# A change to a kernel

A Trainium2 kernel in Tile. Each change is traced through the code before it is run; then its result is given, and at the end why.

## The inputs

From the reference program:

~~~python
kernel_name = 'mk_macaron_d1_jaxref_r8_9a9d88'
~~~

The reference program's inputs, by name, type and shape:

~~~text
L0_attn_X: float32 [16, 256, 256]
L0_attn_Wq: float32 [256, 512]
L0_attn_Wk: float32 [256, 256]
L0_attn_Wv: float32 [256, 256]
L0_attn_Wo: float32 [512, 256]
L0_ffn_w_norm: float32 [256]
L0_ffn_w_router: float32 [256, 32]
L0_ffn_w_gate: float32 [32, 256, 176]
L0_ffn_w_up: float32 [32, 256, 176]
L0_ffn_w_down: float32 [32, 176, 256]
L0_ffn_sw_gate: float32 [256, 704]
L0_ffn_sw_up: float32 [256, 704]
L0_ffn_sw_down: float32 [704, 256]
L0_ffn_w_shared_gate: float32 [256, 1]
~~~

## The kernel

This version passes the check below.

~~~python
from contextlib import ExitStack
import numpy as np
import concourse.bass as bass
import concourse.tile as tile
from concourse import mybir
from concourse._compat import with_exitstack
F32 = mybir.dt.float32
BF16 = mybir.dt.bfloat16
I32 = mybir.dt.int32
AF = mybir.ActivationFunctionType
ALU = mybir.AluOpType
AX = mybir.AxisListType
PSUM = bass.MemoryType.PSUM
DRAM = bass.MemoryType.DRAM
P = 128
NB, T, C = 16, 256, 256
NTOK = NB * T
NT = NTOK // P
GT = 4
NG = NT // GT
GW = GT * P
NH, NKV, HD = 16, 8, 32
E, TOPK, F = 32, 4, 176
FR = 64
FE = F - FR
FS = 704
FC = [(0, 128), (128, 128), (256, 128), (384, 128), (512, 128), (640, FR)]
CAP = 128
LN_EPS = 1e-5
RMS_EPS = 1e-6
SOFTCAP = 50.0
QK_SCALE = 256.0 ** -0.5
TINY = float(np.finfo(np.float32).tiny)
XW = C + E
ET = mybir.EngineType
ROUTE_FILL, SLOT_FILL, FIRST_FILL, EXPERT_FILL, SUM_FILL, PROJECT_FILL = 3.0, 1.7, 6.0, (2.05, 2.3), 17.0, 1.5
LAST_FILL = 8.0
MASK_FILL, ROW_FILL = 4.0, 3.2
WARM = (9, 3)
AHEAD = 3
SPARE, FIRST_SPARE, LAST_SPARE = 4.0, 2.6, 6.0
_COLS = {}
_n = 0
for _name, _w in [("ident", P), ("cos", T), ("sin", T), ("triu", P), ("iota", CAP),
                  ("ustrict", P), ("last", P), ("block", P // NT), ("slot", 1), ("spare", 1), ("base", 1)]:
    _COLS[_name] = (_n, _w)
    _n += _w
NCONST = _n
def _constants():
    k = np.zeros((P, NCONST), np.float32)
    def put(name, value):
        o, w = _COLS[name]
        k[: value.shape[0], o : o + w] = value
    put("ident", np.eye(P))
    inv = (1.0 / np.float32(10000.0) ** (np.arange(0, HD, 2).astype(np.float32) / np.float32(HD))).astype(np.float32)
    freqs = np.arange(T, dtype=np.float32)[:, None] * inv[None, :]
    emb = np.concatenate([freqs, freqs], -1)
    put("cos", np.tile(np.cos(emb).T, (P // HD, 1)))
    sign = np.where(np.arange(HD) < HD // 2, -1.0, 1.0)
    put("sin", np.tile(np.sin(emb).T * sign[:, None], (P // HD, 1)))
    put("triu", np.triu(np.ones((P, P))))
    put("iota", np.tile(np.arange(CAP) + 0.5, (P, 1)))
    p = np.arange(P)[:, None]
    blocks = np.kron(np.eye(P // NT), np.ones((NT, NT)))
    put("ustrict", blocks * np.triu(np.ones((P, P)), 1))
    put("last", np.tile(p % NT == NT - 1, (1, P)))
    put("block", p // NT == np.arange(P // NT))
    put("slot", p + 0.5)
    put("spare", p + NTOK - P)
    put("base", p % NT * P)
    return k
@with_exitstack
def macaron_kernel(ctx: ExitStack, tc: tile.TileContext, X, Wq, Wk, Wv, Wo, w_norm, w_router, w_gate, w_up,
                   w_down, sw_gate, sw_up, sw_down, w_shared_gate, consts, out):
    nc = tc.nc
    xf = X.rearrange("b t c -> (b t) c")
    of = out.rearrange("b t c -> (b t) c")
    ctx.enter_context(tc.manual_schedule(engines={ET.PE}))
    cpool = ctx.enter_context(tc.tile_pool(name="consts", bufs=1))
    dram = ctx.enter_context(tc.tile_pool(name="dram", bufs=1, space=DRAM))
    stat = ctx.enter_context(tc.tile_pool(name="stat", bufs=3))
    rows = ctx.enter_context(tc.tile_pool(name="rows", bufs=2))
    big = ctx.enter_context(tc.tile_pool(name="big", bufs=2, space=PSUM))
    ps1 = ctx.enter_context(tc.tile_pool(name="ps1", bufs=2, space=PSUM))
    kc = cpool.tile([P, NCONST], F32, name="kc")
    x = cpool.tile([P, NT, C], F32, name="x")
    def load_x(g, parts=1):
        for i in range(g * GT, (g + 1) * GT, GT // parts):
            j = i + GT // parts
            nc.sync.dma_start(x[:, i:j, :], xf[i * P : j * P, :].rearrange("(t p) c -> p t c", p=P))
    load_x(0, 2)
    nc.sync.dma_start(kc[:, 0:P], consts[:, 0:P])
    def const(name, parts=P):
        o, w = _COLS[name]
        return kc[:parts, o : o + w]
    ident = const("ident")
    cosb = const("cos").unsqueeze(1).to_broadcast([P, 2, T])
    sinb = const("sin").unsqueeze(1).to_broadcast([P, 2, T])
    slot = const("slot")
    zero = cpool.tile([P, XW], F32, name="zero")
    nc.gpsimd.memset(zero, 0.0)
    power = cpool.tile([P, GT], F32, name="power")
    nc.gpsimd.memset(power, -0.5)
    wnorm = cpool.tile([P, 2], F32, name="wnorm")
    nc.sync.dma_start(wnorm, w_norm.rearrange("(c p) -> p c", p=P))
    wr = cpool.tile([P, 2, E + 1], F32, name="wr")
    nc.sync.dma_start(wr[:, :, 0:E], w_router.rearrange("(c p) e -> p c e", p=P))
    nc.sync.dma_start(wr[:, :, E : E + 1], w_shared_gate.rearrange("(c p) e -> p c e", p=P))
    sw = cpool.tile([P, 2, 2 * FS], F32, name="sw")
    swv = [w.rearrange("(c p) f -> p c f", p=P) for w in (sw_gate, sw_up)]
    f0 = FC[-1][0]
    for s in range(2):
        nc.sync.dma_start(sw[:, :, s * f0 : (s + 1) * f0], swv[s][:, :, 0:f0])
        nc.sync.dma_start(sw[:, :, 2 * f0 + s * FR : 2 * f0 + (s + 1) * FR], swv[s][:, :, f0:FS])
    load_x(1)
    swd = cpool.tile([P, len(FC), C], F32, name="swd")
    nc.sync.dma_start(swd[:, 0:5, :], sw_down[0:640, :].rearrange("(c p) d -> p c d", p=P))
    nc.gpsimd.memset(swd[FR:P, 5, :], 0.0)
    nc.sync.dma_start(swd[0:FR, 5, :], sw_down[640:FS, :])
    for g in range(2, NG):
        load_x(g)
    nc.sync.dma_start(kc[:, P:], consts[:, P:])
    triu = cpool.tile([P, P], BF16, name="triu")
    nc.vector.tensor_copy(triu, const("triu"))
    wq = cpool.tile([P, 2, 2, 2, P], F32, name="wq")
    wk = cpool.tile([P, 2, C], F32, name="wk")
    wv = cpool.tile([P, 2, C], F32, name="wv")
    wo = cpool.tile([P, 2, 2, C], F32, name="wo")
    def load_attention():
        for c in range(2):
            for m in range(2):
                for s in range(2):
                    tc.keep_in_program_order(nc.sync.dma_start(
                        wq[:, c, m, s].rearrange("p (i d) -> p i d", d=HD),
                        Wq[c * P : (c + 1) * P, m * 256 : (m + 1) * 256]
                        .rearrange("p (i s d) -> p s i d", s=2, d=HD)[:, s],
                    ))
        for w, given in ((wk, Wk), (wv, Wv)):
            tc.keep_in_program_order(nc.sync.dma_start(w, given.rearrange("(c p) d -> p c d", p=P)))
        for m in range(2):
            for i in range(4):
                tc.keep_in_program_order(nc.sync.dma_start(
                    wo[HD * i : HD * (i + 1), m],
                    Wo.rearrange("(m i s d) c -> m i d s c", m=2, i=4, s=2)[m, i],
                ))
    ones = cpool.tile([P, HD], F32, name="ones")
    nc.gpsimd.memset(ones, 1.0)
    def warm(count):
        pw = ps1.tile([P, C], F32, tag="aux", name="pw")
        for _ in range(count):
            nc.tensor.matmul(pw, lhsT=zero[:, 0:P], rhs=zero[:, 0:C], start=True, stop=True)
    warm(WARM[0])
    xnT = cpool.tile([P, 2, NTOK], F32, name="xnT")
    mask = cpool.tile([P, E, NT], BF16, name="mask")
    gate = cpool.tile([P, NT], F32, name="gate")
    xtab, acc = [], []
    for n in range(2):
        xt_ = dram.tile([NTOK + CAP, XW], F32, name=f"xtab{n}")
        nc.sync.dma_start(xt_[NTOK:, :], zero)
        xtab.append(xt_)
        acc.append(dram.tile([NTOK + CAP, C], F32, name=f"acc{n}"))
    def clear(n):
        r = (NTOK + CAP) // P
        tc.keep_in_program_order(
            nc.sync.dma_start(
                acc[n].rearrange("(p r) d -> p r d", r=r), zero[:, 0:C].unsqueeze(1).to_broadcast([P, r, C])
            )
        )
    def moments(g):
        mv = stat.tile([P, GT, 2], F32, name="mv", bufs=5)
        for t in range(GT):
            st = stat.tile([P, 6], F32, name="st")
            nc.vector.bn_stats(st, x[:, g * GT + t, :])
            nc.vector.bn_aggr(mv[:, t, :], st)
        return mv
    def root(name, mv, scale, add):
        s = stat.tile([P, GT], F32, name=name, bufs=5)
        nc.gpsimd.tensor_scalar(s, mv[:, :, 1], scale, add, ALU.mult, ALU.add)
        nc.gpsimd.tensor_tensor(s, s, power, ALU.pow)
        return s
    def route(n, g, rows):
        mv = moments(g)
        s2 = root("s2", mv, 1.0 + RMS_EPS, RMS_EPS * LN_EPS)
        s1 = root("s1", mv, 1.0, LN_EPS)
        xa = stat.tile([P, GT], F32, name="xa", bufs=5)
        nc.gpsimd.tensor_scalar(xa, s1, 0.5, 1.0, ALU.mult, ALU.add)
        xb = stat.tile([P, GT], F32, name="xb", bufs=5)
        nc.gpsimd.tensor_mul(xb, s1, mv[:, :, 0])
        nc.gpsimd.tensor_scalar_mul(xb, xb, -0.5)
        yield 0.0
        xr = rows.tile([P, GT, XW], F32, name="xr", bufs=2 if n else 3)
        for t in range(GT):
            i = g * GT + t
            nc.vector.tensor_scalar(
                xr[:, t, 0:C], x[:, i, :], mv[:, t, 0:1], s2[:, t : t + 1], ALU.subtract, ALU.mult
            )
        yield 0.0
        def mixed():
            for t in range(GT):
                i = g * GT + t
                nc.scalar.activation(
                    x[:, i, :], x[:, i, :], AF.Identity, bias=xb[:, t : t + 1], scale=xa[:, t : t + 1]
                )
        for h in range(GT // 2):
            pt = ps1.tile([P, 2, 2, P], F32, tag="mm", name="pt")
            for j in range(2):
                t = 2 * h + j
                for c in range(2):
                    nc.tensor.transpose(pt[:, c, j, :], xr[:, t, c * P : (c + 1) * P], ident)
            i0 = (g * GT + 2 * h) * P
            for c in range(2):
                nc.scalar.activation(
                    xnT[:, c, i0 : i0 + 2 * P], pt[:, c].rearrange("p j t -> p (j t)"), AF.Identity,
                    scale=wnorm[:, c : c + 1],
                )
            yield 0.5
            if h == 0:
                if n or g:
                    mixed()
                yield 0.0
        pl = ps1.tile([P, GT, E + 1], F32, tag="mm", name="pl")
        for t in range(GT):
            i = g * GT + t
            for c in range(2):
                nc.tensor.matmul(
                    pl[:, t, :], lhsT=xnT[:, c, i * P : (i + 1) * P], rhs=wr[:, c, :], start=(c == 0), stop=(c == 1)
                )
        lg = stat.tile([P, GT, E + 1], F32, name="lg", bufs=2)
        nc.vector.tensor_copy(lg, pl)
        nc.vector.tensor_copy(gate[:, g * GT : (g + 1) * GT], lg[:, :, E])
        mx = stat.tile([P, GT, 1], F32, name="mx")
        nc.vector.tensor_reduce(mx[:, :, 0], lg[:, :, 0:E], AX.X, ALU.max)
        ex = stat.tile([P, GT, E], F32, name="ex", bufs=2)
        nc.vector.tensor_sub(ex, lg[:, :, 0:E], mx.to_broadcast([P, GT, E]))
        yield 1.9
        nc.scalar.activation(ex, ex, AF.Exp)
        if n == 0 and g == 0:
            mixed()
        yield 0.0
        tot = stat.tile([P, GT, 1], F32, name="tot")
        nc.vector.tensor_reduce(tot[:, :, 0], ex, AX.X, ALU.add)
        nc.vector.reciprocal(tot, tot)
        pr = stat.tile([P, GT, E + 4], F32, name="pr", bufs=1)
        nc.vector.memset(pr[:, :, E : E + 4], -1.0)
        nc.vector.tensor_mul(ex, ex, tot.to_broadcast([P, GT, E]))
        nc.vector.scalar_tensor_tensor(pr[:, :, 0:E], ex, TINY, ex, ALU.is_ge, ALU.mult)
        nc.gpsimd.tensor_copy(xr[:, :, C:XW], pr[:, :, 0:E])
        nc.sync.dma_start(xtab[n][g * GW : (g + 1) * GW, :].rearrange("(t p) c -> p t c", p=P), xr)
        top = stat.tile([P, GT, 8], F32, name="top")
        hit = stat.tile([P, GT, E + 4], F32, name="hit", bufs=1)
        for t in range(GT):
            nc.vector.max(top[:, t, :], pr[:, t, 0:E])
        nc.vector.memset(top[:, :, TOPK:8], -1.0)
        for t in range(GT):
            nc.vector.match_replace(hit[:, t, :], top[:, t, :], pr[:, t, :], 2.0)
        nc.vector.tensor_single_scalar(
            mask[:, :, g * GT : (g + 1) * GT], hit[:, :, 0:E].rearrange("p t e -> p e t"), 1.5, ALU.is_gt
        )
        yield 0.0
    def slots(pool, idx, q):
        EG, NI = 8, P // NT
        NB_ = EG // NI
        iota = const("iota").unsqueeze(1).to_broadcast([P, NB_, CAP])
        block = [slice(NT * i, NT * (i + 1)) for i in range(NI)]
        pc = ps1.tile([P, NB_, P], F32, tag="mm", name="pc")
        for h in range(NB_):
            for i in range(NI):
                nc.tensor.matmul(
                    pc[block[i], h, :], lhsT=mask[:, q * EG + NI * h + i, :], rhs=triu, start=True, stop=True
                )
        cum = pool.tile([P, NB_, P + 1], F32, name="cum")
        nc.scalar.copy(cum[:, :, 0:P], pc)
        nc.vector.tensor_copy(cum[:, :, P : P + 1], const("base").unsqueeze(1).to_broadcast([P, NB_, 1]))
        cnt = pool.tile([P, NB_], F32, name="cnt")
        nc.vector.tensor_copy(cnt, cum[:, :, P - 1])
        yield 0.3
        px = ps1.tile([P, NB_], F32, tag="aux", name="px")
        nc.tensor.matmul(px, lhsT=const("ustrict"), rhs=cnt, start=True, stop=True)
        lo = pool.tile([P, NB_, 1], F32, name="lo")
        nc.vector.tensor_copy(lo[:, :, 0], px)
        hi = pool.tile([P, NB_, 1], F32, name="hi")
        nc.vector.tensor_add(hi[:, :, 0], lo[:, :, 0], cnt)
        hib = pool.tile([P, NB_, NI], F32, name="hib")
        nc.vector.tensor_mul(
            hib, hi.to_broadcast([P, NB_, NI]), const("block").unsqueeze(1).to_broadcast([P, NB_, NI])
        )
        yield 0.2
        pn = ps1.tile([P, EG], F32, tag="aux", name="pn")
        nc.tensor.matmul(pn, lhsT=const("last"), rhs=hib.rearrange("p h i -> p (h i)"), start=True, stop=True)
        empty = pool.tile([P, EG], F32, name="empty")
        nc.vector.tensor_scalar(empty, pn, slot, const("spare"), ALU.is_le, ALU.mult)
        sel = pool.tile([P, NB_, CAP], F32, name="sel")
        nc.vector.tensor_tensor(sel, iota, lo.to_broadcast([P, NB_, CAP]), ALU.is_ge)
        past = pool.tile([P, NB_, CAP], F32, name="past")
        nc.vector.tensor_tensor(past, iota, hi.to_broadcast([P, NB_, CAP]), ALU.is_ge)
        nc.gpsimd.tensor_sub(sel, sel, past)
        nc.vector.tensor_add(cum[:, :, 0:P], cum[:, :, 0:P], lo.to_broadcast([P, NB_, P]))
        yield 0.2
        row = pool.tile([P, NB_, NI], F32, name="row")
        for i0 in range(0, NI, 2):
            pa = [ps1.tile([P, NB_, P + 1], F32, tag="aux", name="pa") for _ in range(2)]
            for h in range(NB_):
                for j in range(2):
                    r = block[i0 + j]
                    nc.tensor.matmul(pa[j][:, h, :], lhsT=sel[r, h, :], rhs=cum[r, h, :], start=True, stop=True)
            for j in range(2):
                at = row[:, :, i0 + j]
                le = pool.tile([P, NB_, P], F32, name="le")
                nc.vector.tensor_single_scalar(le, pa[j][:, :, 0:P], slot, ALU.is_le)
                nc.vector.tensor_reduce(at, le, AX.X, ALU.add)
                nc.vector.tensor_add(at, at, pa[j][:, :, P])
            if i0 + 2 == NI:
                nc.vector.tensor_add(idx[:, q * EG : (q + 1) * EG], row.rearrange("p h i -> p (h i)"), empty)
            yield 0.5
    def shared(pool, g, last):
        sg = stat.tile([P, GT], F32, name="sg")
        nc.scalar.activation(sg, gate[:, g * GT : (g + 1) * GT], AF.Tanh, scale=0.5)
        nc.vector.tensor_scalar(sg, sg, 1.0, 0.125, ALU.add, ALU.mult)
        act = pool.tile([P, len(FC), GW], F32, name="act")
        cols = slice(g * GW, (g + 1) * GW)
        for k, (f0, fw) in enumerate(FC):
            pg = big.tile([P, 2, GW], F32, tag="big", name="pg")
            if fw == P:
                at = [f0, FC[-1][0] + f0]
                b = pg[:, 1, :]
            else:
                at = [2 * f0]
                b = pg[fw : 2 * fw, 0, :]
            for s, w0 in enumerate(at):
                for c in range(2):
                    nc.tensor.matmul(
                        pg[:, s, :], lhsT=sw[:, c, w0 : w0 + P], rhs=xnT[:, c, cols], start=(c == 0), stop=(c == 1)
                    )
            si = act[:fw, k, :]
            nc.scalar.activation(act[:, k, :], pg[:, 0, :], AF.Tanh, scale=0.5)
            nc.vector.scalar_tensor_tensor(si, si, 1.0, pg[:fw, 0, :], ALU.add, ALU.mult)
            nc.vector.tensor_mul(si, si, b)
            yield 1.7 * len(at)
        for t in range(GT):
            i = g * GT + t
            po = ps1.tile([P, C], F32, tag="mm", name="po")
            for k in range(len(FC)):
                nc.tensor.matmul(
                    po, lhsT=act[:, k, t * P : (t + 1) * P], rhs=swd[:, k, :], start=(k == 0),
                    stop=(k == len(FC) - 1),
                )
            nc.vector.scalar_tensor_tensor(x[:, i, :], po, sg[:, t : t + 1], x[:, i, :], ALU.mult, ALU.add)
            last(i)
            yield 2.6
    def expert(pool, n, e, idx, wd):
        xg = pool.tile([P, XW], F32, name="xg", bufs=AHEAD + 3)
        nc.gpsimd.indirect_dma_start(
            out=xg, out_offset=None, in_=xtab[n],
            in_offset=bass.IndirectOffsetOnAxis(ap=idx[:, e : e + 1], axis=0),
            bounds_check=NTOK + CAP - 1, oob_is_err=True,
        )
        yield
        wgu = pool.tile([P, 2, 2 * F], F32, name="wgu", bufs=3)
        for s, w in enumerate((w_gate, w_up)):
            w = w[e].rearrange("(c p) f -> p c f", p=P)
            nc.sync.dma_start(wgu[:, :, s * FE : (s + 1) * FE], w[:, :, 0:FE])
            nc.sync.dma_start(wgu[:, :, 2 * FE + s * FR : 2 * FE + (s + 1) * FR], w[:, :, FE:F])
        nc.sync.dma_start(wd[:, 0], w_down[e, 0:FE, :])
        nc.sync.dma_start(wd[0:FR, 1], w_down[e, FE:F, :])
        pt = ps1.tile([P, 2, P], F32, tag="mm", name="pte")
        for c in range(2):
            nc.tensor.transpose(pt[:, c, :], xg[:, c * P : (c + 1) * P], ident)
        xgT = pool.tile([P, 2, P], F32, name="xgT", bufs=2)
        for c in range(2):
            nc.scalar.activation(xgT[:, c, :], pt[:, c, :], AF.Identity, scale=wnorm[:, c : c + 1])
        yield
        pg = ps1.tile([P, 3, P], F32, tag="aux", name="pge")
        for n_, w0, fw in ((0, 0, FE), (2, 2 * FE, 2 * FR), (1, FE, FE)):
            for c in range(2):
                nc.tensor.matmul(
                    pg[:fw, n_, :], lhsT=wgu[:, c, w0 : w0 + fw], rhs=xgT[:, c, :], start=(c == 0), stop=(c == 1)
                )
        si = pool.tile([FE, 2, P], F32, name="sie", bufs=2)
        a = pg[:FE].rearrange("p n t -> p t n")[:, :, 0:3:2].rearrange("p t n -> p n t")
        nc.scalar.activation(si, a, AF.Tanh, scale=0.5)
        nc.vector.scalar_tensor_tensor(si, si, 1.0, a, ALU.add, ALU.mult)
        nc.vector.tensor_mul(si[:, 0, :], si[:, 0, :], pg[:FE, 1])
        nc.vector.tensor_mul(si[:FR, 1, :], si[:FR, 1, :], pg[FR : 2 * FR, 2])
        yield
        po = ps1.tile([P, C], F32, tag="aux", name="poe")
        for k in range(2):
            nc.tensor.matmul(po, lhsT=si[:, k, :], rhs=wd[:, k, :], start=(k == 0), stop=(k == 1))
        y = pool.tile([P, C], F32, name="y", bufs=4)
        nc.vector.tensor_scalar(y, po, xg[:, C + e : C + e + 1], 0.25, ALU.mult, ALU.mult)
        nc.gpsimd.indirect_dma_start(
            out=acc[n], out_offset=bass.IndirectOffsetOnAxis(ap=idx[:, e : e + 1], axis=0),
            in_=y, in_offset=None, bounds_check=NTOK + CAP - 1, oob_is_err=True, compute_op=ALU.add,
        )
        yield
    def read_sums(pool, n, g, bufs):
        a = pool.tile([P, GT, C], F32, name="a", bufs=bufs)
        nc.sync.dma_start(a, acc[n][g * GW : (g + 1) * GW, :].rearrange("(t p) c -> p t c", p=P))
        return a
    def add_sums(g, a):
        nc.gpsimd.tensor_add(x[:, g * GT : (g + 1) * GT, :], x[:, g * GT : (g + 1) * GT, :], a)
    made = [[] for _ in range(NG)]
    def project(pool, g):
        a = read_sums(pool, 0, g, 1)
        yield 0.0
        add_sums(g, a)
        yield 0.0
        mv = moments(g)
        s1 = root("s1", mv, 1.0, LN_EPS)
        hb = stat.tile([P, GT], F32, name="hb")
        nc.gpsimd.tensor_mul(hb, s1, mv[:, :, 0])
        nc.gpsimd.tensor_scalar_mul(hb, hb, -1.0)
        yield 0.0
        for t in range(GT):
            nc.scalar.activation(
                a[:, t, :], x[:, g * GT + t, :], AF.Identity, bias=hb[:, t : t + 1], scale=s1[:, t : t + 1]
            )
        yield 0.0
        hT = pool.tile([P, 2, GW], F32, name="hT")
        for p in range(GT // 2):
            pt = ps1.tile([P, 2, 2, P], F32, tag="mm", name="pta")
            for j in range(2):
                t = 2 * p + j
                for c in range(2):
                    nc.tensor.transpose(pt[:, c, j, :], a[:, t, c * P : (c + 1) * P], ident)
            nc.scalar.copy(
                hT[:, :, 2 * p * P : 2 * (p + 1) * P].rearrange("p c (j t) -> p c j t", t=P), pt
            )
            yield 0.5
        def turned(dst, weights):
            pq = ps1.tile([P, GW], F32, tag="mm", name="pq")
            for c in range(2):
                nc.tensor.matmul(pq, lhsT=weights[:, c, :], rhs=hT[:, c, :], start=(c == 0), stop=(c == 1))
            qs = pool.tile([P, 2, T], F32, name="qs", bufs=2)
            nc.vector.stream_shuffle(
                qs.rearrange("p b t -> p (b t)"), pq, [(d + HD // 2) % HD for d in range(HD)]
            )
            dst = dst.rearrange("p (b t) -> p b t", t=T)
            nc.vector.tensor_mul(dst, pq.rearrange("p (b t) -> p b t", t=T), cosb)
            nc.gpsimd.tensor_mul(qs, qs, sinb)
            nc.gpsimd.tensor_add(dst, dst, qs)
        qT = pool.tile([P, 2, 2, GW], F32, name="qT", bufs=2)
        kT = pool.tile([P, 2, GW], F32, name="kT", bufs=2)
        made[g] += [qT, kT]
        for m in range(2):
            turned(kT[:, m, :], wk[:, :, m * P : (m + 1) * P])
            yield 1.75
            for s in range(2):
                turned(qT[:, m, s, :], wq[:, :, m, s, :])
                yield 1.75
            if m == 0:
                v = pool.tile([P, GT, NKV, HD], F32, name="v", bufs=2)
                made[g].append(v)
                for p in range(GT // 2):
                    pv = ps1.tile([P, 2, C], F32, tag="mm", name="pv")
                    for j in range(2):
                        t = 2 * p + j
                        for c in range(2):
                            nc.tensor.matmul(
                                pv[:, j, :], lhsT=hT[:, c, t * P : (t + 1) * P], rhs=wv[:, c, :], start=(c == 0),
                                stop=(c == 1),
                            )
                    nc.vector.tensor_copy(
                        v[:, 2 * p : 2 * (p + 1)].rearrange("p j h d -> p j (h d)"), pv
                    )
                    yield 1.75
    def exponentials(dst, sc):
        parts = [dst[:, 2 * h : 2 * h + 2] for h in range(2)]
        flat = [p.rearrange("p i m s t -> p i (m s t)") for p in parts]
        for h in range(2):
            nc.scalar.activation(flat[h], sc[h], AF.Tanh, scale=QK_SCALE / SOFTCAP)
        for h in range(2):
            nc.scalar.activation(flat[h], flat[h], AF.Exp, scale=SOFTCAP)
            diag = parts[h][..., 0:P].rearrange("p i m s t -> p (i m s) t")
            nc.gpsimd.affine_select(
                out=diag, in_=diag, compare_op=ALU.is_ge, fill=0.0,
                base=0, pattern=[[0, diag.shape[1]], [1, P]], channel_multiplier=-1,
            )
    def scores(pool, b, chunks, qT, kT, k0):
        t0, w = b * T, T - k0
        dst = pool.tile([P, 4, len(chunks), 2, w], F32, name=f"p{w}", bufs=3 - len(chunks))
        sc = [big.tile([P, 2, 2 * T], F32, tag="big", name="sc") for _ in range(2)]
        for n_, m in enumerate(chunks):
            for i in range(4):
                r = slice(HD * i, HD * (i + 1))
                nc.tensor.matmul(
                    sc[i // 2][:, i % 2, n_ * 2 * w : (n_ + 1) * 2 * w].rearrange("p (s t) -> p s t", s=2),
                    lhsT=kT[r, m, t0 + k0 : t0 + k0 + P], rhs=qT[r, m, :, t0 + k0 : t0 + T],
                    start=True, stop=True,
                )
        exponentials(dst, sc)
        return [dst[:, :, n_] for n_ in range(len(chunks))]
    def late_sums(pool, pa, pb):
        dst = pool.tile([P, 4, 2, P], F32, name="plate", bufs=1)
        nc.vector.tensor_add(dst, pa[:, :, :, P:T], pb)
        return dst
    def values(pool, u, v, pa, pb, pc, yT):
        _, b, m = u
        y = ps1.tile([P, 2, T], F32, tag="aux", name="y")
        den = ps1.tile([P, 2, T], F32, tag="aux", name="den")
        late = slice(P, T)
        va, vb = [[v[:, 2 * b + j, 4 * m + i, :] for i in range(4)] for j in range(2)]
        products = [
            (y, slice(0, T), va, pa, True, False),
            (y, late, vb, pb, False, True),
        ]
        if pc is None:
            products = [(den, slice(0, T), [ones] * 4, pa, True, False)] + products
            products += [(den, late, [ones] * 4, pb, False, True)]
        else:
            products = [(den, slice(0, P), [ones] * 4, pa[:, :, :, 0:P], True, True)] + products
            products += [(den, late, [ones] * 4, pc, True, True)]
        for dst, at, w, p, start, stop in products:
            for i in range(4):
                nc.tensor.matmul(dst[HD * i : HD * (i + 1), :, at], lhsT=w[i], rhs=p[:, i], start=start, stop=stop)
        dT = pool.tile([P, 2 * T // HD, HD], F32, name="dT")
        nc.vector.transpose(dT.rearrange("p n d -> p (n d)"), den.rearrange("p s t -> p (s t)"))
        rc = stat.tile([P, 2 * T // HD, 1], F32, name="rc")
        nc.vector.reciprocal(rc, dT[:, :, 0:1])
        rb = pool.tile([P, 2 * T // HD, HD], F32, name="rb")
        nc.vector.transpose(rb, rc.to_broadcast([P, 2 * T // HD, HD]))
        nc.vector.tensor_mul(
            yT[:, m].rearrange("p s t -> p (s t)"), y.rearrange("p s t -> p (s t)"),
            rb.rearrange("p n d -> p (n d)"),
        )
    def project_out(g, b, yT):
        for qh in range(2):
            t = g * GT + 2 * b + qh
            po = ps1.tile([P, C], F32, tag="mm", name="poa")
            for c in range(4):
                nc.tensor.matmul(
                    po, lhsT=yT[:, c // 2, c % 2, qh * P : (qh + 1) * P], rhs=wo[:, c // 2, c % 2, :],
                    start=(c == 0), stop=(c == 3),
                )
            nc.vector.tensor_add(x[:, t, :], po, x[:, t, :])
    def advance(work, count=1):
        for _ in range(count if work else 0):
            next(work, None)
    class Fill:
        def __init__(self, pool, last=lambda i: None):
            self.ready = 0
            self.done = 0
            self.left = 0.0
            self.steps = 0
            self.works = [shared(pool, g, last) for g in range(NG)]
        def step(self):
            if self.done >= min(self.ready, NG):
                return None
            cost = next(self.works[self.done], None)
            if cost is None:
                self.done += 1
                self.steps = 0
                return self.step()
            self.steps += 1
            return cost
        def gates(self):
            while self.steps % (len(FC) + GT) < len(FC) and self.step() is not None:
                pass
        def take(self, us):
            self.left += us
            while self.left > 0:
                cost = self.step()
                if cost is None:
                    self.left = 0.0
                    return
                self.left -= cost
        def finish(self, groups):
            while self.done < groups and self.step() is not None:
                pass
    def feed_forward(n, pool, works, fill, routed=None):
        for g, work in works.items():
            later = [works.get(g + d) for d in range(3)]
            next(work)
            if g == 0:
                next(later[1])
            fill.take(ROUTE_FILL)
            advance(work, 2)
            advance(later[1])
            if n == 0 and g == 0:
                warm(WARM[1])
            fill.take(ROUTE_FILL)
            advance(work, 2)
            advance(later[2])
            fill.ready = g + 1
            fill.take(ROUTE_FILL)
            next(work)
        if n == 0:
            routed.close()
            clear(0)
            load_attention()
        idx = pool.tile([P, E], I32, name="idx")
        fill.take(MASK_FILL)
        with tc.tile_pool(name=f"slots{n}", bufs=4, side="right", reuse_waits="tile") as sp:
            works = [slots(sp, idx, q) for q in range(E // 8)]
            for step in range(5):
                for w in works:
                    next(w)
                    fill.take(SLOT_FILL if step < 3 else ROW_FILL)
        fill.take(FIRST_FILL)
        wds = [pool.tile([FE, 2, C], F32, name=f"wd{i}") for i in range(3)]
        for wd in wds:
            nc.gpsimd.memset(wd[FR:FE, 1, :], 0.0)
        steps = [expert(pool, n, e, idx, wds[e % 3]) for e in range(E)]
        for e in range(AHEAD):
            next(steps[e])
        with tc.manual_schedule(engines={ET.Pool}):
            for e in range(E + 2):
                if e + AHEAD < E:
                    next(steps[e + AHEAD])
                for late in range(3):
                    if 0 <= e - late < E:
                        next(steps[e - late], None)
                fill.take(EXPERT_FILL[n])
    sh = ctx.enter_context(tc.tile_pool(name="shared", bufs=1))
    fill = Fill(sh)
    proj = ExitStack()
    with tc.tile_pool(name="ffn0", bufs=1) as pool:
        rows0 = ExitStack()
        xrows = rows0.enter_context(tc.tile_pool(name="rows0", bufs=3, side="right"))
        first = {g: route(0, g, xrows) for g in range(NG)}
        advance(first[0], 2)
        feed_forward(0, pool, first, fill, rows0)
        clear(1)
        ordered = ExitStack()
        ordered.enter_context(tc.manual_schedule(engines={ET.DVE, ET.Activation, ET.Pool}))
        pp = proj.enter_context(tc.tile_pool(name="proj", bufs=1, side="right", reuse_waits="tile"))
        projects = {0: project(pp, 0)}
        next(projects[0])
        fill.take(SUM_FILL)
        advance(projects[0], 2)
        fill.take(FIRST_FILL)
        next(projects[0])
        fill.take(PROJECT_FILL)
        advance(projects[0], 2)
        fill.finish(2)
        projects[1] = project(pp, 1)
        for k in range(8):
            advance(projects[1], k in (0, 2, 4, 6))
            advance(projects[0])
            fill.take(PROJECT_FILL if k < 6 else 0.0)
        advance(projects[1], 2)
        projects[2] = project(pp, 2)
        next(projects[2])
    def store(i, tiles=1):
        nc.sync.dma_start(
            of[i * P : (i + tiles) * P, :].rearrange("(t p) c -> p t c", p=P), x[:, i : i + tiles, :]
        )
    sums, late = {}, []
    def end(i, engine=nc.vector):
        if i // GT in sums:
            engine.tensor_add(x[:, i, :], x[:, i, :], sums[i // GT][:, i % GT, :])
            store(i)
        else:
            late.append(i)
    fill2 = Fill(sh, end)
    with tc.tile_pool(name="attn", bufs=1, reuse_waits="tile") as pool:
        early, later, routing = {}, {}, {}
        def spare_time(us):
            (fill if fill.done < NG else fill2).take(us)
        for n in range(2 * NG + 1):
            g, b = divmod(n, 2)
            past = divmod(n - 1, 2)
            mine, ahead = projects.get(g + 1), projects.get(g + 2)
            def between():
                if mine is None:
                    fill2.step()
                else:
                    advance(mine)
            def unit_values(m):
                if n:
                    values(pool, (*past, m), made[past[0]][2], early.pop((*past, m)), later[past][m], sums_of[m], yT)
            def unit_sums(m):
                return late_sums(pool, early[(*past, m)], later[past][m]) if 1 < n < 2 * NG - 1 else None
            sums_of = {}
            if n:
                yT = pool.tile([P, 2, 2, T], F32, name="yT")
                sums_of[0] = unit_sums(0)
            unit_values(0)
            if n:
                sums_of[1] = unit_sums(1)
            if b == 0:
                advance(ahead)
            if g < NG:
                early[g, b, 0] = scores(pool, b, [0], *made[g][:2], 0)[0]
            between()
            if b == 1:
                advance(ahead)
            advance(routing.get(g - 2))
            unit_values(1)
            if g < NG:
                early[g, b, 1] = scores(pool, b, [1], *made[g][:2], 0)[0]
            if n < 2 * NG - 1:
                between()
            if b == 1:
                advance(routing.get(g - 1))
            if n == 0:
                advance(mine, 2)
            elif g < NG:
                project_out(*past, yT)
            if b == 0 and g < NG:
                advance(routing.get(g - 2))
            elif b == 1:
                advance(routing.get(g - 1))
                advance(routing.get(g - 2))
            if g < NG:
                later[g, b] = scores(pool, b, [0, 1], *made[g][:2], P)
            else:
                fill2.step()
                project_out(*past, yT)
                advance(routing.get(g - 2))
            if b == 0:
                if g >= 1:
                    routing[g - 1] = route(1, g - 1, rows)
                    next(routing[g - 1])
                    fill2.ready = max(g - 1, 0)
                advance(mine, 1 if n == 0 else 2)
                if g < 2:
                    spare_time(FIRST_SPARE)
                elif g == NG - 1:
                    fill2.step()
                advance(ahead)
                advance(routing.get(g - 2))
            else:
                advance(mine)
                if g < NG - 2:
                    spare_time(FIRST_SPARE if g == 0 else SPARE)
                elif g == NG - 2:
                    fill2.gates()
                else:
                    fill2.take(LAST_SPARE)
                advance(mine)
                advance(ahead, 2)
                if g + 3 < NG:
                    projects[g + 3] = project(pp, g + 3)
                    next(projects[g + 3])
            fill.finish(min(g + 3, NG))
        advance(routing[NG - 2], 2)
        advance(routing[NG - 1])
        fill2.ready = NG - 1
        fill2.take(LAST_FILL)
        ordered.close()
    proj.close()
    with tc.tile_pool(name="ffn1", bufs=1, reuse_waits="tile") as pool:
        feed_forward(1, pool, {NG - 1: routing[NG - 1]}, fill2)
        begun = fill2.done
        with tc.tile_pool(name="sums", bufs=1, side="right", reuse_waits="tile") as sp:
            for g in [begun, *range(begun), *range(begun + 1, NG)]:
                sums[g] = read_sums(sp, 1, g, NG)
            for g in range(begun):
                add_sums(g, sums[g])
                store(g * GT, GT)
            for i in late:
                if i // GT >= begun:
                    end(i, nc.gpsimd)
            fill2.finish(NG)
_INS = ["L0_attn_X", "L0_attn_Wq", "L0_attn_Wk", "L0_attn_Wv", "L0_attn_Wo", "L0_ffn_w_norm", "L0_ffn_w_router",
        "L0_ffn_w_gate", "L0_ffn_w_up", "L0_ffn_w_down", "L0_ffn_sw_gate", "L0_ffn_sw_up", "L0_ffn_sw_down",
        "L0_ffn_w_shared_gate"]
def kernel(**inputs):
    import concourse.bacc as bacc
    from concourse.bass_utils import run_bass_kernel_spmd
    nc = bacc.Bacc("TRN2", target_bir_lowering=False, num_devices=1)
    arrays, args = {}, []
    given = {name: np.ascontiguousarray(inputs[name]) for name in _INS}
    given["constants"] = _constants()
    for name, a in given.items():
        arrays[f"in_{name}"] = a
        args.append(nc.dram_tensor(f"in_{name}", a.shape, mybir.dt.from_np(a.dtype), kind="ExternalInput").ap())
    args.append(nc.dram_tensor("out_0", (NB, T, C), F32, kind="ExternalOutput").ap())
    with tile.TileContext(nc) as tc:
        macaron_kernel(tc, *args)
    return run_bass_kernel_spmd(nc, [arrays], core_ids=[0]).results[0]["out_0"]
~~~

## The check

Each version is built for the chip and then run in the instruction-level simulator with its race detector on. The run must end, and the outputs must be finite and agree with the reference within bounds. A version can fail by a data race, a semaphore race, a deadlock, NaN or inf, wrong values, a read of memory that it has not written, or a refusal by the build. The simulator fills memory that was never written with NaN and refuses most reads of bytes that still belong to an earlier tile. Tile gives a tile its slot at its first write; tiles of one tag take their slots in the order in which the code first writes them, while other ready work may be reordered; a deadlock over slots is found when the kernel is built. The race detector takes semaphore waits and drains, with what follows from them, as order. Queue order serves between TensorE's matmuls and transposes, except in the row-tile case below; on another engine it does not order a compute instruction's write after an earlier compute instruction's read, whatever the distance. It also counts as data races, when nothing orders them, two engines on one PSUM bank and 32-partition quadrant, reads included; two matmuls from different row tiles of one tiling mode into one bank and quadrant; and two Pool instructions in which different Q7 cores both read or both write the same 16 partitions, the cores being counted from each operand's start partition. A wait on an engine's compute instruction covers its earlier compute instructions. Most reads of SBUF or PSUM bytes last written under another tensor's name are refused, padding included.

## Change 1, to the kernel above

~~~diff
--- before.py
+++ after.py
@@ -312,41 +312,64 @@
             if i0 + 2 == NI:
                 nc.vector.tensor_add(idx[:, q * EG : (q + 1) * EG], row.rearrange("p h i -> p (h i)"), empty)
             yield 0.5
-    def shared(pool, g, last):
+    def shared(pool, g, last, paired, wide):
         sg = stat.tile([P, GT], F32, name="sg")
         nc.scalar.activation(sg, gate[:, g * GT : (g + 1) * GT], AF.Tanh, scale=0.5)
         nc.vector.tensor_scalar(sg, sg, 1.0, 0.125, ALU.add, ALU.mult)
         act = pool.tile([P, len(FC), GW], F32, name="act")
         cols = slice(g * GW, (g + 1) * GW)
-        for k, (f0, fw) in enumerate(FC):
+        rest = len(FC) - 1
+        for k in range(rest + 1) if paired is None else [rest, *range(rest)]:
+            f0, fw = FC[k]
             pg = big.tile([P, 2, GW], F32, tag="big", name="pg")
-            if fw == P:
-                at = [f0, FC[-1][0] + f0]
-                b = pg[:, 1, :]
-            else:
-                at = [2 * f0]
-                b = pg[fw : 2 * fw, 0, :]
+            at = [f0, FC[-1][0] + f0] if fw == P else [2 * f0]
             for s, w0 in enumerate(at):
                 for c in range(2):
                     nc.tensor.matmul(
                         pg[:, s, :], lhsT=sw[:, c, w0 : w0 + P], rhs=xnT[:, c, cols], start=(c == 0), stop=(c == 1)
                     )
-            si = act[:fw, k, :]
-            nc.scalar.activation(act[:, k, :], pg[:, 0, :], AF.Tanh, scale=0.5)
-            nc.vector.scalar_tensor_tensor(si, si, 1.0, pg[:fw, 0, :], ALU.add, ALU.mult)
-            nc.vector.tensor_mul(si, si, b)
+            if fw == P:
+                parts = [(act[:, k, :], pg[:, 0, :], pg[:, 1, :])]
+            elif paired is not None:
+                halves = [(slice(h * fw, (h + 1) * fw), slice(h * GW // 2, (h + 1) * GW // 2)) for h in range(2)]
+                parts = [(act[r, k, t], pg[0:fw, 0, t], pg[fw : 2 * fw, 0, t]) for r, t in halves]
+            else:
+                nc.scalar.activation(act[:, k, :], pg[:, 0, :], AF.Tanh, scale=0.5)
+                parts = [(act[0:fw, k, :], pg[0:fw, 0, :], pg[fw : 2 * fw, 0, :])]
+            for si, a, b in parts:
+                if fw == P or paired is not None:
+                    nc.scalar.activation(si, a, AF.Tanh, scale=0.5)
+                nc.vector.scalar_tensor_tensor(si, si, 1.0, a, ALU.add, ALU.mult)
+                nc.vector.tensor_mul(si, si, b)
             yield 1.7 * len(at)
-        for t in range(GT):
+        if paired is not None:
+            pos = big.tile([P, 2, GW], F32, tag="big", name="pos")
+            pos = [pos[:, h, 0:C] for h in range(2)]
+            if wide():
+                pos += [ps1.tile([P, C], F32, tag="aux", name="pos") for _ in range(2)]
+            else:
+                more = big.tile([P, 2, GW], F32, tag="big", name="pos")
+                pos += [more[:, h, 0:C] for h in range(2)]
+            pos = [pos[t % 2 * 2 + t // 2] for t in range(GT)]
+            for t in (0, 2, 1, 3):
+                r = slice(t // 2 * FR, (t // 2 + 1) * FR)
+                nc.tensor.matmul(
+                    pos[t], lhsT=act[r, rest, t * P : (t + 1) * P], rhs=paired[r, :], start=True, stop=False
+                )
+        for n, t in enumerate(range(GT) if paired is None else (0, 2, 1, 3)):
             i = g * GT + t
-            po = ps1.tile([P, C], F32, tag="mm", name="po")
-            for k in range(len(FC)):
+            if paired is not None:
+                po = pos[t]
+            else:
+                po = ps1.tile([P, C], F32, tag="mm", name="po")
+            for k in range(rest + 1 if paired is None else rest):
                 nc.tensor.matmul(
-                    po, lhsT=act[:, k, t * P : (t + 1) * P], rhs=swd[:, k, :], start=(k == 0),
-                    stop=(k == len(FC) - 1),
+                    po, lhsT=act[:, k, t * P : (t + 1) * P], rhs=swd[:, k, :], start=(k == 0 and paired is None),
+                    stop=(k == rest if paired is None else k == rest - 1),
                 )
             nc.vector.scalar_tensor_tensor(x[:, i, :], po, sg[:, t : t + 1], x[:, i, :], ALU.mult, ALU.add)
             last(i)
-            yield 2.6
+            yield (2.6 if paired is None else 2.1 if n else 3.4)
     def expert(pool, n, e, idx, wd):
         xg = pool.tile([P, XW], F32, name="xg", bufs=AHEAD + 3)
         nc.gpsimd.indirect_dma_start(
@@ -541,10 +564,14 @@
             self.done = 0
             self.left = 0.0
             self.steps = 0
-            self.works = [shared(pool, g, last) for g in range(NG)]
+            self.paired = None
+            self.wide = False
+            self.works = [None] * NG
+            self.begin = lambda g: shared(pool, g, last, self.paired, lambda: self.wide)
         def step(self):
             if self.done >= min(self.ready, NG):
                 return None
+            self.works[self.done] = self.works[self.done] or self.begin(self.done)
             cost = next(self.works[self.done], None)
             if cost is None:
                 self.done += 1
@@ -600,6 +627,10 @@
         for wd in wds:
             nc.gpsimd.memset(wd[FR:FE, 1, :], 0.0)
         steps = [expert(pool, n, e, idx, wds[e % 3]) for e in range(E)]
+        twice = pool.tile([P, C], F32, name="twice")
+        for h in range(2):
+            nc.sync.dma_start(twice[h * FR : (h + 1) * FR, :], sw_down[640:FS, :])
+        fill.paired = twice
         for e in range(AHEAD):
             next(steps[e])
         with tc.manual_schedule(engines={ET.Pool}):
@@ -619,6 +650,8 @@
         first = {g: route(0, g, xrows) for g in range(NG)}
         advance(first[0], 2)
         feed_forward(0, pool, first, fill, rows0)
+        if n == 0:
+            fill.paired = None
         clear(1)
         ordered = ExitStack()
         ordered.enter_context(tc.manual_schedule(engines={ET.DVE, ET.Activation, ET.Pool}))
@@ -751,6 +784,7 @@
             for i in late:
                 if i // GT >= begun:
                     end(i, nc.gpsimd)
+            fill2.wide = True
             fill2.finish(NG)
 _INS = ["L0_attn_X", "L0_attn_Wq", "L0_attn_Wk", "L0_attn_Wv", "L0_attn_Wo", "L0_ffn_w_norm", "L0_ffn_w_router",
         "L0_ffn_w_gate", "L0_ffn_w_up", "L0_ffn_w_down", "L0_ffn_sw_gate", "L0_ffn_sw_up", "L0_ffn_sw_down",
~~~

### Trace

1. The hunks, in order.
 - `shared` gains `paired` and `wide`. With `paired` set, the 64-wide chunk (k=5) comes first. Its tanh/gate result is split into two halves: token columns 0:256 on rows 0:64 of `act[:, 5]`, columns 256:512 on rows 64:128.
 - The down-projection, when paired, uses four `pos` accumulators. They come from one `big` tile plus either two `ps1` "aux" tiles (wide) or a second `big` tile `more`. Four K=64 matmuls open the groups, then five K=128 matmuls per tile close them. Step costs become 3.4 and 2.1.
 - `Fill` creates its works lazily, with `self.paired` read at the start of a group.
 - `feed_forward` allocates `twice` [128, 256], loads it with two DMAs and sets `fill.paired`.
 - The main body gains `if n == 0: fill.paired = None`.
 - `fill2.wide = True` is set before the last `fill2.finish(NG)`.

2. Split operands. For h=1, `act[64:128, 5, 256:512]` is written from `pg[0:64, 0, 256:512]` and `pg[64:128, 0, 256:512]`. The `scalar_tensor_tensor` has one SBUF input (`si`) and one PSUM input (`a`), and the `tensor_mul` likewise, so the PSUM page's limit of one PSUM tensor input holds. The matmul for t=2 reads `act[64:128, 5, 256:384]`, which h=1 wrote. For t=1 it reads `act[0:64, 5, 128:256]`, which h=0 wrote. The other halves of chunk 5 are not read in paired mode. In unpaired mode the full-height tanh is kept, so rows 64:128 are written before the K=128 read against the zeroed `swd[64:128, 5]`. No unwritten byte is read.

3. `twice`. Both DMAs write all 128 rows from `sw_down[640:704]`, 64 rows each, so either row half pairs with the right weights. The values therefore match the old chunk 5 sum.

4. PSUM banks of `pos`. The tile is [128, 2, 512] fp32, 4 KiB or two banks. `pos[:, 0, 0:C]` and `pos[:, 1, 0:C]` lie in different banks. The remap `pos[t % 2 * 2 + t // 2]` gives t=0→0, t=2→1, t=1→2, t=3→3. So tile `pos` holds t=0 and t=2, and `more` holds t=1 and t=3. The row tile at 0 (t=0) and the row tile at 64 (t=2) write different banks. Each bank carries one group with one `start=True`, so per the Trainium skill's PSUM page no clear of has_written bits reaches another open group. The later K=128 matmuls are not row tiles of the 64-row mode. No conflict here.

5. `if n == 0`. At function level the last assignment to `n` before this line is `for n in range(2)` over `xtab`, which leaves n=1. The test is false, and `fill.paired` stays bound to the ffn0 tile. Question: does a group still read `twice` after `ffn0` closes? That needs the schedule of `fill`.

6. Hand count for `fill` (time given against cost consumed).
 - At g=0 the first two takes find `ready` 0 and reset `left`; the third gives 3.0. Groups 1 to 7 give 9 each: 66.
 - MASK_FILL gives 4: 70. Slots give 12×1.7 + 8×3.2 = 46: 116. FIRST_FILL gives 6: 122.
 - An unpaired group costs 5×3.4 + 1.7 + 4×2.6 = 29.1. Four groups cost 116.4, so group 4 has begun at 122, before `fill.paired = twice`, and runs unpaired to 145.5.
 - Experts give 34×2.05 = 69.7: 191.7. A paired group costs 1.7 + 17 + 3.4 + 3×2.1 = 28.4. Group 5 ends at 173.9, group 6 at 202.3.
 - Then SUM_FILL 17, FIRST_FILL 6 and PROJECT_FILL 1.5 give 216.2. `fill.finish(2)` does nothing. The k loop gives 6×1.5: 225.2. The last two trips give 0.0 with `left` negative.
 - Group 7 consumes 204.0 after chunk 5, 221.0 after chunk 4, 224.4 after t=0 and 226.5 after t=2. There it stops, with t=1 and t=3 outstanding.

7. So the four `paired` matmuls of group 7 are issued in the step that reaches 224.4, inside `ffn0`. No group begins later, and `twice` is not read after the pool closes. The dead `if` does no harm by itself. `fill2` is a separate object, whose `paired` comes from the ffn1 tile while that pool is open.

8. The state left by step 6 matters for PSUM. `wide()` is false for `fill`, so group 7 holds both slots of `big` (bufs=2, one tag "big"). Tile `pos` is finished after t=2. Tile `more` has its opening matmuls written, and its `k in range(rest)` matmuls and its DVE reads for t=1 and t=3 are traced only when `fill` is stepped again.

9. Next uses of `big`, in program order. In the attention loop at n=0 (g=0, b=0): `scores(pool, b, [0], ...)` allocates two `sc` tiles; `between()` advances `projects[1]`, not `fill`; then `scores(..., [1], ...)`; `advance(mine, 2)`; then `later[g, b] = scores(pool, b, [0, 1], ...)`. Only after these does `spare_time(FIRST_SPARE)` reach `fill`. `fill.finish(min(g + 3, NG))` is later still.

10. Can `scores` run on one free slot? With one chunk, i=0,1 write `sc[0]` and i=2,3 write `sc[1]`. `sc[0]` is complete after i=1, so its Tanh may read and release it, and `sc[1]` may take that same slot. A deadlock at the first call is therefore not certain.

11. With `[0, 1]` that escape closes. The loop is `for n_, m in enumerate(chunks): for i in range(4)`. The order is sc[0], sc[0], sc[1], sc[1], then for m=1 sc[0], sc[0], sc[1], sc[1]. `sc[0]` still has matmuls due after the first write of `sc[1]`, so both slots are needed together. One is held by `more`.

12. Can t=1 and t=3 run first to free `more`? `ctx.enter_context(tc.manual_schedule(engines={ET.PE}))` covers the whole kernel, so TensorE follows the written order. The ten matmuls that finish t=1 and t=3 are written after the `scores` matmuls. `sc[1]` waits for the release of `more`, that release waits for the DVE reads of t=1 and t=3, and those wait for matmuls behind `sc[1]` on TensorE. The cycle is closed. In the old code each `po` took and gave back a `ps1` "mm" slot within one step, so a half-done group held nothing in `big`.

13. Remaining places. Earlier interruptions of groups 5 and 6 are harmless, since in ffn0 only `shared` uses `big`. In ffn1 nothing but `fill2` uses it, and the wide form takes "aux" only after the experts have all been traced. `twice` adds 1 KiB per partition; the total with `proj`, `shared` and the constants cannot be formed without the builder's layout.

14. Weighing. The operand, bank and data checks close. The false `if n == 0` looks like the flaw but reads nothing stale. The fault met is the half-finished paired group 7 keeping a `big` slot while TensorE's fixed order demands two for the `[0, 1]` scores. It depends on fixed Python counts, not on timing, so it should arise on every build. The expected result is a slot deadlock found when the kernel is built.

Verdict before the run: it deadlocks (chance of passing: 5 in 100).

### Result

The version deadlocked.

~~~text
DeadlockException: Deadlock detected!
Tile a_3355 (needed by I-3356, InstDMACopy from kernel.py::420) is waiting for a slot of tag 'a' (without tag= or offset=, a tile's tag is its name) of pool 'proj' (bufs=1); all of that tag's slots are held by a_3088.
Tile sc_3156 (needed by I-3159, InstMatmult from kernel.py::508) is waiting for a slot of tag 'big' of pool 'big' (bufs=2); all of that tag's slots are held by pos_3005, sc_3155.
If the tiles on a line above must be live at the same time, raise bufs= for their tag or give some of them another tag.
  line 803, in kernel: with tile.TileContext(nc) as tc:
~~~

## Trying a fix

Steps 8, 11 and 12 found it: pos_3005 is group 7's `more`, sc_3155 and sc_3156 are likely the `[0, 1]` scores pair. a_3355 likely waits behind. The false `if n == 0` of step 5 lets group 7 begin paired; clearing must be unconditional.

~~~diff
--- before.py
+++ after.py
@@ -651,6 +651,5 @@
         advance(first[0], 2)
         feed_forward(0, pool, first, fill, rows0)
-        if n == 0:
-            fill.paired = None
+        fill.paired = None
         clear(1)
         ordered = ExitStack()
~~~

By the count of step 6, group 6 has begun paired when the clear runs at 191.7 and ends at 202.3, within SUM_FILL. Group 7 then begins unpaired and reaches 226.2 with two tiles left, but each `po` returns its "mm" slot within a step, so `scores` gets both `big` slots. Remaining risks are ffn1, which the deadlock hid: the wide form, and 64-row matmuls followed by 128-row ones in one bank. They look sound. Chance of passing: 86 in 100.

The patched version passed the check.

The pass confirms that an unconditional clear breaks the cycle; the patched version was not run on a chip. It cures the fault: a half-done group 7 holds no "big" slot. Group 7 of `fill` gives up the paired form, while groups 5 and 6 and `fill2` keep it. Finishing group 7 before the attention loop would also free the slot, but would take that filler work from the loop.

## Why change 1 failed

Tile keeps a slot for a tile until its last use. Under `manual_schedule(engines={ET.PE})`, a tile whose finishing matmuls are written later cannot give its slot to an earlier matmul. Before the change `shared` left no tile of "big" unfinished at a `yield`: each `pg` was read out within its step, and each `po` came from `ps1`. The clear restores that for the one group of `fill` that is still unfinished when the attention loop begins to use "big".

On a chip. The build stops while the instructions are being ordered, so no program exists and nothing reaches a chip.

The trace in hindsight. The forecast was right. Steps 6, 8, 11 and 12 decided it, and their counts hold. Step 7 is false where it says that the dead `if` does no harm by itself, and step 14 passes over it too lightly: nothing stale is read, but the paired form stays on when group 7 begins, and the patched version shows that clearing it there is enough.

The message confirms the tag, the two holders and that the build finds the cycle. It does not say which of the two "pos" tiles is held, nor which `scores` call stalled; the `[0, 1]` call is the likely one. The open space doubt of step 13 is settled by the pass, since `twice` is still allocated in both feed-forward calls.

To carry over. When a generator that is advanced by a time budget starts holding tiles of a shared tag across yields, count where the budget stops it and whether another user of that tag, written before the generator's remaining work on an engine of fixed order, needs more slots at once than are left.
